# First full version of a hand-synchronised layernorm + selective-scan + int4/LoRA feed-forward layer, software-pipelined over four batch rows on all five engines

A Trainium2 kernel in raw Bass, reviewed for correctness before it was run.

## The reference

~~~python
import numpy as np
import jax
import jax.numpy as jnp
def _softmax(x, axis=-1):
    return jax.nn.softmax(x, axis=axis)
def _gelu(x):
    return jax.nn.gelu(x, approximate=True)
def _silu(x):
    return jax.nn.silu(x)
def _sigmoid(x):
    return jax.nn.sigmoid(x)
def _layernorm(x, axis=-1, eps=1e-05):
    m = jnp.mean(x, axis=axis, keepdims=True)
    v = jnp.var(x, axis=axis, keepdims=True)
    return (x - m) / jnp.sqrt(v + eps)
def _scatter_add(tgt, idx, src, axis=0):
    return tgt.at[idx].add(src)
def _segment_sum(src, seg, n):
    return jax.ops.segment_sum(src, seg, n)
kernel_name = 'mk_prb_d1_jaxref_r4_2d08ed'
def setup_inputs(seed: int=0):
    np.random.seed(seed)
    _w = jnp.asarray
    def _L0_attn_setup():
        import jax, jax.numpy as jnp
        import numpy as np
        D, STATE, CONV = (256, 16, 4)
        B_, L_ = (8, 512)
        def _ssm_forward(x, conv_w, conv_b, Wd, bd, Wb, Wc, log_a, Wg, bg, Wo, bo):
            b, l, d = x.shape
            xt = jnp.transpose(x, (0, 2, 1))
            xc = jax.lax.conv_general_dilated(xt, conv_w, window_strides=(1,), padding=[(CONV - 1, 0)], feature_group_count=d, dimension_numbers=('NCH', 'OIH', 'NCH'))
            xc = jnp.transpose(xc + conv_b[None, :, None], (0, 2, 1))
            xc = jax.nn.silu(xc)
            delta = jax.nn.softplus(jnp.einsum('bld,ed->ble', xc, Wd) + bd)
            Bm = jnp.einsum('bld,nd->bln', xc, Wb)
            Cm = jnp.einsum('bld,nd->bln', xc, Wc)
            A = -jnp.exp(log_a)
            def step(h, inputs):
                dt, bt, ct, xt_ = inputs
                decay = jnp.exp(A[None] * dt[:, :, None])
                inp = dt[:, :, None] * xt_[:, :, None] * bt[:, None, :]
                h = decay * h + inp
                y = jnp.einsum('bdn,bn->bd', h, ct)
                return (h, y)
            h0 = jnp.zeros((b, d, STATE), dtype=x.dtype)
            seq = (jnp.moveaxis(delta, 1, 0), jnp.moveaxis(Bm, 1, 0), jnp.moveaxis(Cm, 1, 0), jnp.moveaxis(xc, 1, 0))
            _, ys = jax.lax.scan(step, h0, seq)
            y = jnp.moveaxis(ys, 0, 1)
            gate = jax.nn.sigmoid(jnp.einsum('bld,ed->ble', x, Wg) + bg)
            return jnp.einsum('bld,ed->ble', y * gate, Wo) + bo
        key = jax.random.key(seed)
        ks = jax.random.split(key, 12)
        s = 0.02
        return {'x': jax.random.normal(ks[0], (B_, L_, D), dtype=jnp.float32), 'conv_w': jax.random.normal(ks[1], (D, 1, CONV), dtype=jnp.float32) * s, 'conv_b': jnp.zeros((D,), dtype=jnp.float32), 'Wd': jax.random.normal(ks[2], (D, D), dtype=jnp.float32) * s, 'bd': jnp.zeros((D,), dtype=jnp.float32), 'Wb': jax.random.normal(ks[3], (STATE, D), dtype=jnp.float32) * s, 'Wc': jax.random.normal(ks[4], (STATE, D), dtype=jnp.float32) * s, 'log_a': jnp.log(jnp.tile(jnp.linspace(1.0, STATE, STATE, dtype=jnp.float32), (D, 1))), 'Wg': jax.random.normal(ks[5], (D, D), dtype=jnp.float32) * s, 'bg': jnp.zeros((D,), dtype=jnp.float32), 'Wo': jax.random.normal(ks[6], (D, D), dtype=jnp.float32) * s, 'bo': jnp.zeros((D,), dtype=jnp.float32)}
    _L0_attn_in = _L0_attn_setup()
    def _L0_ffn_setup():
        import jax, jax.numpy as jnp
        import numpy as np
        INT4_QMAX = 7.0
        def simulate_quantize_int4(w):
            scale = jnp.max(jnp.abs(w)) / INT4_QMAX
            q = jnp.clip(jnp.round(w / scale), -8.0, 7.0)
            return q * scale
        key = jax.random.key(seed)
        k_x, k_w, k_bias, k_a, k_b = jax.random.split(key, 5)
        d_in, features, rank = (256, 256, 16)
        x = jax.random.normal(k_x, (4, 2048, d_in), dtype=jnp.float32)
        kernel = jax.random.normal(k_w, (d_in, features), dtype=jnp.float32)
        bias = jax.random.normal(k_bias, (features,), dtype=jnp.float32)
        a = jax.random.normal(k_a, (d_in, rank), dtype=jnp.float32) * (1.0 / np.sqrt(d_in))
        b = jax.random.normal(k_b, (rank, features), dtype=jnp.float32) * 0.01
        return {'x': x, 'kernel': kernel, 'bias': bias, 'a': a, 'b': b}
    _L0_ffn_in = _L0_ffn_setup()
    _d = {'L0_attn_x': _L0_attn_in['x'], 'L0_attn_conv_w': _L0_attn_in['conv_w'], 'L0_attn_conv_b': _L0_attn_in['conv_b'], 'L0_attn_Wd': _L0_attn_in['Wd'], 'L0_attn_bd': _L0_attn_in['bd'], 'L0_attn_Wb': _L0_attn_in['Wb'], 'L0_attn_Wc': _L0_attn_in['Wc'], 'L0_attn_log_a': _L0_attn_in['log_a'], 'L0_attn_Wg': _L0_attn_in['Wg'], 'L0_attn_bg': _L0_attn_in['bg'], 'L0_attn_Wo': _L0_attn_in['Wo'], 'L0_attn_bo': _L0_attn_in['bo'], 'L0_ffn_kernel': _L0_ffn_in['kernel'], 'L0_ffn_bias': _L0_ffn_in['bias'], 'L0_ffn_a': _L0_ffn_in['a'], 'L0_ffn_b': _L0_ffn_in['b']}
    _x0 = _d['L0_attn_x']
    _d['L0_attn_x'] = jax.random.normal(jax.random.fold_in(jax.random.key(seed), 1), (4, 1024, 256), dtype=_x0.dtype)
    del _x0
    return _d
def reference(L0_attn_x, L0_attn_conv_w, L0_attn_conv_b, L0_attn_Wd, L0_attn_bd, L0_attn_Wb, L0_attn_Wc, L0_attn_log_a, L0_attn_Wg, L0_attn_bg, L0_attn_Wo, L0_attn_bo, L0_ffn_kernel, L0_ffn_bias, L0_ffn_a, L0_ffn_b):
    def _L0_attn_ref(x, conv_w, conv_b, Wd, bd, Wb, Wc, log_a, Wg, bg, Wo, bo):
        import jax, jax.numpy as jnp
        import numpy as np
        D, STATE, CONV = (256, 16, 4)
        B_, L_ = (8, 512)
        def _ssm_forward(x, conv_w, conv_b, Wd, bd, Wb, Wc, log_a, Wg, bg, Wo, bo):
            b, l, d = x.shape
            xt = jnp.transpose(x, (0, 2, 1))
            xc = jax.lax.conv_general_dilated(xt, conv_w, window_strides=(1,), padding=[(CONV - 1, 0)], feature_group_count=d, dimension_numbers=('NCH', 'OIH', 'NCH'))
            xc = jnp.transpose(xc + conv_b[None, :, None], (0, 2, 1))
            xc = jax.nn.silu(xc)
            delta = jax.nn.softplus(jnp.einsum('bld,ed->ble', xc, Wd) + bd)
            Bm = jnp.einsum('bld,nd->bln', xc, Wb)
            Cm = jnp.einsum('bld,nd->bln', xc, Wc)
            A = -jnp.exp(log_a)
            def step(h, inputs):
                dt, bt, ct, xt_ = inputs
                decay = jnp.exp(A[None] * dt[:, :, None])
                inp = dt[:, :, None] * xt_[:, :, None] * bt[:, None, :]
                h = decay * h + inp
                y = jnp.einsum('bdn,bn->bd', h, ct)
                return (h, y)
            h0 = jnp.zeros((b, d, STATE), dtype=x.dtype)
            seq = (jnp.moveaxis(delta, 1, 0), jnp.moveaxis(Bm, 1, 0), jnp.moveaxis(Cm, 1, 0), jnp.moveaxis(xc, 1, 0))
            _, ys = jax.lax.scan(step, h0, seq)
            y = jnp.moveaxis(ys, 0, 1)
            gate = jax.nn.sigmoid(jnp.einsum('bld,ed->ble', x, Wg) + bg)
            return jnp.einsum('bld,ed->ble', y * gate, Wo) + bo
        return _ssm_forward(x, conv_w, conv_b, Wd, bd, Wb, Wc, log_a, Wg, bg, Wo, bo)
    def _L0_ffn_ref(x, kernel, bias, a, b):
        import jax, jax.numpy as jnp
        import numpy as np
        INT4_QMAX = 7.0
        def simulate_quantize_int4(w):
            scale = jnp.max(jnp.abs(w)) / INT4_QMAX
            q = jnp.clip(jnp.round(w / scale), -8.0, 7.0)
            return q * scale
        w = simulate_quantize_int4(kernel)
        y = jnp.einsum('bsd,df->bsf', x, w) + bias
        lora = jnp.einsum('bsr,rf->bsf', jnp.einsum('bsd,dr->bsr', x, a), b)
        return y + lora
    x = L0_attn_x
    xn = _layernorm(x, axis=-1)
    x = x + _L0_attn_ref(xn, L0_attn_conv_w, L0_attn_conv_b, L0_attn_Wd, L0_attn_bd, L0_attn_Wb, L0_attn_Wc, L0_attn_log_a, L0_attn_Wg, L0_attn_bg, L0_attn_Wo, L0_attn_bo) + _L0_ffn_ref(xn, L0_ffn_kernel, L0_ffn_bias, L0_ffn_a, L0_ffn_b)
    return x
_drawn_inputs = setup_inputs
def setup_inputs(seed=0):
    import zlib
    import numpy as np
    out = dict(_drawn_inputs(seed))
    spreads = {'L0_attn_conv_b': (0.0, 0.8),
     'L0_attn_bd': (0.0, 0.8),
     'L0_attn_bg': (0.0, 0.8),
     'L0_attn_bo': (0.0, 0.8)}
    factors = {'L0_attn_conv_w': 8.0,
     'L0_attn_Wd': 8.0,
     'L0_attn_Wb': 8.0,
     'L0_attn_Wc': 8.0,
     'L0_attn_log_a': 8.0,
     'L0_attn_Wg': 8.0,
     'L0_attn_Wo': 8.0,
     'L0_ffn_a': 8.0,
     'L0_ffn_b': 8.0}
    for name, (base, spread) in spreads.items():
        noise = np.random.default_rng([zlib.crc32(name.encode()), seed]).standard_normal(out[name].shape)
        drawn = base * np.exp(spread * noise) if base else spread * noise
        out[name] = jnp.asarray(drawn.astype(out[name].dtype))
    for name, factor in factors.items():
        out[name] = (out[name] * factor).astype(out[name].dtype)
    return out
~~~

## The kernel

A first version; none has passed the check yet.

The kernel computes x + SSM(LN(x)) + FFN(LN(x)) for four rows of 1024 tokens, keeping 64 channels × 2 states on the partitions and running each recurrence as one flattened 2×1024 scan. While one row is scanned, the front end of the next row (norm, transpose, conv, softplus, B/C projection) and the output product of the previous row fill the gaps on each engine. B and C are split into three bf16 parts so that a 0/1 selection matmul broadcasts them without loss. The int4 quantiser is refined to a correctly rounded quotient, and the LoRA product is folded into the same weight.

~~~python
from contextlib import ExitStack
import concourse.bass as bass
from concourse import mybir
ALU = mybir.AluOpType
ACT = mybir.ActivationFunctionType
AX = mybir.AxisListType
F32 = mybir.dt.float32
BF16 = mybir.dt.bfloat16
RMAX = bass.bass_isa.ReduceOp.max
P = 128
ROUND = 12582912.0
SPLIT = 6144.0
QMAX = 7.0
EPS = 1e-5
FRONT_ORDER = [("T", 0, 0), ("T", 0, 1), ("V", 0, 0), ("V", 0, 1), ("Z", 0, 0), ("Z", 0, 1),
               ("T", 1, 0), ("T", 1, 1), ("X", 0, 0), ("V", 1, 0), ("V", 1, 1),
               ("Z", 1, 0), ("Z", 1, 1), ("X", 1, 0)]
FRONT_USES = len(FRONT_ORDER)
STATS_STEP = (0, 2)
T_STEP = (1, 3)
V_STEP = (2, 4)
Z_STEP = (3, 5)
X_STEP = (4, 6)
EXTRAS = {3: [("E", 0)], 5: [("E", 1)], 6: [("E", 2), ("G", 0), ("G", 1)],
          7: [("E", 3), ("G", 2), ("G", 3)]}
def build_layer(nc, x, conv_w, conv_b, Wd, bd, Wb, Wc, log_a, Wg, bg, Wo, bo, kern, bias, a, b_, out):
    NB, L, D = x.shape
    STATE = Wb.shape[0]
    TAPS = conv_w.shape[2]
    RANK = a.shape[1]
    PAD = TAPS - 1
    HALVES = D // P
    BLOCKS = 2 * HALVES
    STEPS = STATE // 2
    TILES = 2 * STEPS
    CH = 512
    CHUNKS = L // CH
    TT = CH // P
    RING = 4
    PARTS = 3
    BCR = 2 * STATE
    assert HALVES == 2 and CHUNKS == 2 and STATE == 16 and BCR == 32
    def front_no(row, kind, k, i):
        return FRONT_USES * row + FRONT_ORDER.index((kind, k, i))
    def extras(step, has_out):
        return [e for e in EXTRAS.get(step, []) if has_out or e[0] == "G"]
    def side_no(row, step, what, has_out):
        n = 0
        for s in range(step):
            n += 2 + len(extras(s, has_out))
        n += ([("C", 0), ("C", 1)] + extras(step, has_out)).index(what)
        per = 2 * STEPS + 8
        return n if not has_out else per * row - 4 + n
    LAST_OUT = (2 * STEPS + 8) * NB - 4
    def tile_no(row, i):
        return TILES * row + i
    with ExitStack() as ctx:
        def sb(name, shape, dt=F32):
            return ctx.enter_context(nc.sbuf_tensor(name, shape, dt))
        def pb(name, shape, dt=F32):
            return ctx.enter_context(nc.psum_tensor(name, shape, dt))
        def sem(name):
            return ctx.enter_context(nc.semaphore(name))
        dt_rep = sb("dt_rep", [P, 2, BLOCKS, L])
        u_rep = sb("u_rep", [P, 2, BLOCKS, L])
        bc_parts = sb("bc_parts", [PARTS * BCR, 2, L], BF16)
        c_sb = sb("c_sb", [P, 2, L])
        xnT_front = sb("xnT_front", [P, HALVES, PAD + L])
        xnT_gate = sb("xnT_gate", [P, HALVES, L])
        xnT_out = sb("xnT_out", [P, HALVES, L])
        decay = sb("decay", [P, 2, 2, L])
        hbuf = sb("hbuf", [P, RING, 2, L])
        yg = sb("yg", [P, HALVES, L])
        xin = sb("xin", [P, TT, D])
        xh = sb("xh", [P, HALVES, CH])
        xc = sb("xc", [P, HALVES, CH])
        sp_log = sb("sp_log", [P, HALVES, CH])
        sp_lin = sb("sp_lin", [P, HALVES, CH])
        bc_rest = sb("bc_rest", [2 * BCR, CH])
        xres = sb("xres", [P, 2, 2, D])
        WdT = sb("WdT", [P, HALVES, D])
        WgT = sb("WgT", [P, HALVES, D])
        WoT = sb("WoT", [P, HALVES, D])
        Wff = sb("Wff", [P, HALVES, D])
        WbcT = sb("WbcT", [P, HALVES, PARTS, BCR])
        taps = sb("taps", [P, HALVES * TAPS, P])
        ident = sb("ident", [P, P])
        sum_n2 = sb("sum_n2", [P, 64])
        pick = sb("pick", [PARTS * BCR, BCR, 64], BF16)
        bias_parts = sb("bias_parts", [P, 2, D], BF16)
        ones = sb("ones", [P, P], BF16)
        a_col = sb("a_col", [P, BLOCKS, STEPS])
        bd_col = sb("bd_col", [P, HALVES])
        bg_col = sb("bg_col", [P, HALVES])
        cb_col = sb("cb_col", [P, HALVES])
        cw_col = sb("cw_col", [P, HALVES, TAPS])
        stats = sb("stats", [P, TT, 6])
        mv = sb("mv", [P, TT, 2])
        var_eps = sb("var_eps", [P, TT])
        neg_mean = sb("neg_mean", [P, TT])
        minus_half = sb("minus_half", [P, TT])
        rstd = sb("rstd", [P, TT])
        nmr = sb("nmr", [P, TT])
        mx = sb("mx", [P, 4])
        scale_hi = sb("scale_hi", [P, 1], BF16)
        scale = sb("scale", [P, 8])
        h0 = hbuf[:, 0].rearrange("p s l -> p (s l)")
        wd_nat = h0[:, 0:512].rearrange("p (h d) -> p h d", h=2)
        wg_nat = h0[:, 512:1024].rearrange("p (h d) -> p h d", h=2)
        wo_nat = h0[:, 1024:1536].rearrange("p (h d) -> p h d", h=2)
        h1 = hbuf[:, 1].rearrange("p s l -> p (s l)")
        wbc_nat = h1[0:BCR, 0:D]
        kern_nat = h1[:, 512:1024]
        quant = h1[:, 1024:1536]
        h2 = hbuf[:, 2].rearrange("p s l -> p (s l)")
        a_nat = h2[:, 0:HALVES * RANK].rearrange("p (h r) -> p h r", h=HALVES)
        b_nat = h2[0:RANK, 512:512 + D]
        aT = h2[0:RANK, 1024:1024 + D]
        la_nat = h2[:, 1536:1536 + BLOCKS * STATE].rearrange("p (k n) -> p k n", k=BLOCKS)
        pick_f = h2[0:PARTS * BCR, 1664:1664 + BCR]
        q_hi = h1[:, 1536:2048]
        h3 = hbuf[:, 3].rearrange("p s l -> p (s l)")
        brow = h3[:, 0:D]
        brow2 = h3[:, D:2 * D]
        b_hi = h3[:, 512:512 + D // 2].bitcast(BF16)
        b_mid = h3[:, 768:768 + D // 2].bitcast(BF16)
        b_rest = h3[:, 1024:1024 + D]
        b_rest2 = h3[:, 1280:1280 + D]
        q_lo = h3[:, 1536:2048]
        q_res = hbuf[:, 0, 1, 512:1024]
        y_ps = pb("y_ps", [P, HALVES, L])
        b_ps = pb("b_ps", [P, L])
        side = pb("side", [P, CH])
        front = pb("front", [P, CH])
        y_bank = y_ps[:].rearrange("p h (c t) -> p (h c) t", t=CH)
        w_loaded = sem("w_loaded")
        ident_made = sem("ident_made")
        pool_memsets = sem("pool_memsets")
        dve_chain = sem("dve_chain")
        absmax_all = sem("absmax_all")
        absmax_own = sem("absmax_own")
        w_transposed = sem("w_transposed")
        w_evicted = sem("w_evicted")
        aT_evicted = sem("aT_evicted")
        ab_made = sem("ab_made")
        a_exp = sem("a_exp")
        dve_setup = sem("dve_setup")
        x_loaded = sem("x_loaded")
        ln_stats = sem("ln_stats")
        ln_link = sem("ln_link")
        rstd_ready = sem("rstd_ready")
        nmr_ready = sem("nmr_ready")
        xn_ready = sem("xn_ready")
        front_filled = sem("front_filled")
        front_drained = sem("front_drained")
        xc_ready = sem("xc_ready")
        sp_abs = sem("sp_abs")
        sp_exp = sem("sp_exp")
        sp_ready = sem("sp_ready")
        dt_ready = sem("dt_ready")
        u_ready = sem("u_ready")
        bc_hi = sem("bc_hi")
        bc_mid = sem("bc_mid")
        bc_ready = sem("bc_ready")
        dt_spread = sem("dt_spread")
        u_spread = sem("u_spread")
        gate_copied = sem("gate_copied")
        out_copied = sem("out_copied")
        b_filled = sem("b_filled")
        side_filled = sem("side_filled")
        side_drained = sem("side_drained")
        decay_ready = sem("decay_ready")
        inp_ready = sem("inp_ready")
        h_ready = sem("h_ready")
        prod_ready = sem("prod_ready")
        summed = sem("summed")
        y_gated = sem("y_gated")
        xres_loaded = [sem(f"xres_loaded{i}") for i in range(2)]
        out_stored = [sem(f"out_stored{i}") for i in range(2)]
        DT_DMAS = 16 * 4 * CHUNKS
        x_chunk = x.rearrange("b (c t p) d -> b c p t d", p=P, c=CHUNKS)
        x_pair = x.rearrange("b (j t p) d -> b j p t d", p=P, t=2)
        out_pair = out.rearrange("b (j t p) d -> b j p t d", p=P, t=2)
        block = ctx.enter_context(nc.Block())
        @block.sync
        def _(sp):
            def load_x(row, k):
                if k == 1:
                    sp.wait_ge(front_filled, front_no(row, "T", 0, 1) + 1)
                elif row > 0:
                    sp.wait_ge(front_filled, front_no(row - 1, "T", 1, 1) + 1)
                sp.dma_start(xin[:], x_chunk[row, k]).then_inc(x_loaded, 16)
            def spread(row, k, par):
                for made, ready, rep, done in ((sp_lin, dt_ready, dt_rep, dt_spread),
                                               (sp_log, u_ready, u_rep, u_spread)):
                    sp.wait_ge(ready, HALVES * (CHUNKS * row + k + 1))
                    for blk in range(2):
                        for n2 in range(2):
                            dst = rep[64 * n2:64 * n2 + 64, par, blk:blk + 3:2, k * CH:(k + 1) * CH]
                            sp.dma_start(dst, made[64 * blk:64 * blk + 64]).then_inc(done, 16)
            def copy_gate(row):
                sp.wait_ge(front_drained, front_no(row, "T", 1, 1) + 1)
                for k in range(CHUNKS):
                    sp.dma_start(xnT_gate[:, :, k * CH:(k + 1) * CH],
                                 xnT_front[:, :, PAD + k * CH:PAD + (k + 1) * CH]).then_inc(gate_copied, 16)
            def load_res(row, j):
                n = 2 * row + j // 2
                if n > 0:
                    sp.wait_ge(out_stored[j % 2], 16 * n)
                sp.dma_start(xres[:, j % 2], x_pair[row, j]).then_inc(xres_loaded[j % 2], 16)
            def store(row, j, n):
                sp.wait_ge(side_drained, n + 1)
                sp.dma_start(out_pair[row, j], xres[:, j % 2]).then_inc(out_stored[j % 2], 16)
            def batch(b, has_front, has_out):
                if has_front:
                    load_x(b + 1, 0)
                if has_out:
                    load_res(b - 1, 0)
                    load_res(b - 1, 1)
                if has_front:
                    load_x(b + 1, 1)
                if has_out:
                    store(b - 1, 0, side_no(b, 3, ("E", 0), True))
                    load_res(b - 1, 2)
                if has_front:
                    spread(b + 1, 0, (b + 1) % 2)
                if has_out:
                    store(b - 1, 1, side_no(b, 5, ("E", 1), True))
                    load_res(b - 1, 3)
                if has_front:
                    spread(b + 1, 1, (b + 1) % 2)
                if has_out:
                    store(b - 1, 2, side_no(b, 6, ("E", 2), True))
                    store(b - 1, 3, side_no(b, 7, ("E", 3), True))
                    sp.wait_ge(side_filled, side_no(b, 7, ("E", 3), True) + 1)
                sp.wait_ge(gate_copied, 32 * (b + 1))
                sp.dma_start(xnT_out[:], xnT_gate[:]).then_inc(out_copied, 16)
                if has_front:
                    sp.wait_ge(side_filled, side_no(b, 7, ("G", 3), has_out) + 1)
                    sp.wait_ge(out_copied, 16 * (b + 1))
                    copy_gate(b + 1)
            load_x(0, 0)
            wd2 = [w.rearrange("(h p) d -> p h d", p=P) for w in (Wd, Wg, Wo)]
            sp.dma_start(wd_nat, wd2[0]).then_inc(w_loaded, 16)
            sp.dma_start(wg_nat, wd2[1]).then_inc(w_loaded, 16)
            sp.dma_start(wo_nat, wd2[2]).then_inc(w_loaded, 16)
            sp.dma_start(wbc_nat[0:STATE, :], Wb).then_inc(w_loaded, 16)
            sp.dma_start(wbc_nat[STATE:BCR, :], Wc).then_inc(w_loaded, 16)
            sp.dma_start(cw_col[:], conv_w.rearrange("(h p) o k -> p h (o k)", p=P)).then_inc(w_loaded, 16)
            for col, vec in ((cb_col, conv_b), (bd_col, bd), (bg_col, bg)):
                sp.dma_start(col[:], vec.rearrange("(h p) -> p h", p=P),
                             allow_slow_non_contiguous=True).then_inc(w_loaded, 16)
            sp.dma_start(kern_nat.rearrange("p (h f) -> p h f", h=HALVES),
                         kern.rearrange("(h p) f -> p h f", p=P)).then_inc(w_loaded, 16)
            sp.dma_start(a_nat, a.rearrange("(h p) r -> p h r", p=P)).then_inc(w_loaded, 16)
            sp.dma_start(b_nat, b_).then_inc(w_loaded, 16)
            for n2 in range(2):
                sp.dma_start(la_nat[64 * n2:64 * n2 + 64],
                             log_a.rearrange("(k p) n -> p k n", p=64)).then_inc(w_loaded, 16)
            sp.dma_start(brow, bo.rearrange("(o d) -> o d", o=1).broadcast_to([P, D])).then_inc(w_loaded, 16)
            sp.dma_start(brow2, bias.rearrange("(o d) -> o d", o=1).broadcast_to([P, D])).then_inc(w_loaded, 16)
            load_x(0, 1)
            spread(0, 0, 0)
            spread(0, 1, 0)
            copy_gate(0)
            for b in range(NB):
                batch(b, b < NB - 1, b > 0)
            for j in range(2):
                load_res(NB - 1, j)
            for j in range(4):
                store(NB - 1, j, LAST_OUT + j)
                if j < 2:
                    load_res(NB - 1, j + 2)
            for s in out_stored:
                sp.wait_ge(s, 16 * 2 * NB)
        W_DMAS = 16
        @block.gpsimd
        def _(pool):
            nc.gpsimd.memset(ident[:], 0.0).then_inc(pool_memsets, 1)
            pool.wait_ge(pool_memsets, 1)
            nc.gpsimd.affine_select(out=ident[:], in_=ident[:], compare_op=ALU.not_equal, fill=1.0, base=0,
                                    pattern=[[-1, P]], channel_multiplier=1).then_inc(ident_made, 1)
            nc.gpsimd.memset(xnT_front[:, :, 0:PAD], 0.0).then_inc(pool_memsets, 1)
            nc.gpsimd.memset(decay[:, :, :, 0:1], 0.0).then_inc(pool_memsets, 1)
            nc.gpsimd.memset(minus_half[:], -0.5).then_inc(pool_memsets, 1)
            pool.wait_ge(pool_memsets, 4)
            pool.wait_ge(absmax_own, 1)
            nc.gpsimd.partition_all_reduce(mx[:, 3:4], mx[:, 2:3], P, RMAX).then_inc(absmax_all, 1)
            def inv_std(row, k):
                c = CHUNKS * row + k
                pool.wait_ge(ln_stats, c + 1)
                if c > 0:
                    pool.wait_ge(xn_ready, c)
                nc.gpsimd.tensor_tensor(rstd[:], var_eps[:], minus_half[:], ALU.pow).then_inc(rstd_ready, 1)
                pool.wait_ge(rstd_ready, c + 1)
                nc.gpsimd.tensor_tensor(nmr[:], neg_mean[:], rstd[:], ALU.mult).then_inc(nmr_ready, 1)
            def delta_and_u(row, k):
                c = CHUNKS * row + k
                for h in range(HALVES):
                    pool.wait_ge(sp_ready, HALVES * c + h + 1)
                    nc.gpsimd.tensor_tensor(sp_lin[:, h], sp_lin[:, h], sp_log[:, h],
                                            ALU.add).then_inc(dt_ready, 1)
                for h in range(HALVES):
                    pool.wait_ge(dt_ready, HALVES * c + h + 1)
                    pool.wait_ge(xc_ready, HALVES * c + h + 1)
                    nc.gpsimd.tensor_tensor(sp_log[:, h], sp_lin[:, h], xc[:, h],
                                            ALU.mult).then_inc(u_ready, 1)
            def times_c(row, m, p, has_out):
                t = tile_no(row, 2 * m + p)
                if p == 0:
                    pool.wait_ge(side_drained, side_no(row, m, ("C", 1), has_out) + 1)
                pool.wait_ge(h_ready, t + 1)
                tile = hbuf[:, (2 * m + p) % RING]
                nc.gpsimd.tensor_tensor(tile, tile, c_sb[:, m % 2].unsqueeze(1).broadcast_to([P, 2, L]),
                                        ALU.mult).then_inc(prod_ready, 1)
            def batch(b, has_front, has_out):
                for m in range(STEPS):
                    for k in range(CHUNKS):
                        if has_front and X_STEP[k] == m:
                            delta_and_u(b + 1, k)
                        if has_front and STATS_STEP[k] == m:
                            inv_std(b + 1, k)
                    for p in range(HALVES):
                        times_c(b, m, p, has_out)
            inv_std(0, 0)
            delta_and_u(0, 0)
            inv_std(0, 1)
            delta_and_u(0, 1)
            for b in range(NB):
                batch(b, b < NB - 1, b > 0)
        @block.scalar
        def _(act):
            def norm(row, k):
                c = CHUNKS * row + k
                act.wait_ge(nmr_ready, c + 1)
                for tt in range(TT):
                    ins = nc.scalar.activation(xin[:, tt], xin[:, tt], ACT.Identity,
                                               bias=nmr[:, tt:tt + 1], scale=rstd[:, tt:tt + 1])
                ins.then_inc(xn_ready, 1)
            def evict_T(row, k):
                for h in range(HALVES):
                    if h == 0 and row > 0:
                        act.wait_ge(gate_copied, 32 * row)
                    act.wait_ge(front_filled, front_no(row, "T", k, h) + 1)
                    nc.scalar.copy(xnT_front[:, h, PAD + k * CH:PAD + (k + 1) * CH],
                                   front[:]).then_inc(front_drained, 1)
            def conv_act(row, k):
                c = CHUNKS * row + k
                if c > 0:
                    act.wait_ge(u_ready, HALVES * c)
                for h in range(HALVES):
                    act.wait_ge(front_filled, front_no(row, "V", k, h) + 1)
                    nc.scalar.activation(xh[:, h], front[:], ACT.Identity, bias=cb_col[:, h:h + 1])
                    nc.scalar.activation(xc[:, h], front[:], ACT.Tanh,
                                         bias=cb_col[:, h:h + 1]).then_inc(front_drained, 1)
            def softplus(row, k):
                c = CHUNKS * row + k
                if c > 0:
                    act.wait_ge(dt_spread, 64 * c)
                    act.wait_ge(u_spread, 64 * c)
                for h in range(HALVES):
                    act.wait_ge(front_filled, front_no(row, "Z", k, h) + 1)
                    nc.scalar.activation(sp_log[:, h], front[:], ACT.Abs,
                                         bias=bd_col[:, h:h + 1]).then_inc(sp_abs, 1)
                    nc.scalar.activation(sp_lin[:, h], front[:], ACT.Relu,
                                         bias=bd_col[:, h:h + 1]).then_inc(front_drained, 1)
                for h in range(HALVES):
                    act.wait_ge(sp_abs, HALVES * c + h + 1)
                    nc.scalar.activation(sp_log[:, h], sp_log[:, h], ACT.Exp, scale=-1.0).then_inc(sp_exp, 1)
                for h in range(HALVES):
                    act.wait_ge(sp_exp, HALVES * c + h + 1)
                    nc.scalar.activation(sp_log[:, h], sp_log[:, h], ACT.Ln, bias=1.0).then_inc(sp_ready, 1)
            def bc_high(row, k, par):
                act.wait_ge(front_filled, front_no(row, "X", k, 0) + 1)
                nc.scalar.copy(bc_parts[:, par, k * CH:(k + 1) * CH], front[0:PARTS * BCR]).then_inc(bc_hi, 1)
            def make_decay(row, par, m, p):
                i = 2 * m + p
                t = tile_no(row, i)
                if i == 0:
                    act.wait_ge(dt_spread, DT_DMAS * (row + 1))
                if t >= 2:
                    act.wait_ge(h_ready, t - 1)
                for blk in range(2):
                    kb = 2 * p + blk
                    ins = nc.scalar.activation(decay[:, i % 2, blk, 1:L], dt_rep[:, par, kb, 1:L], ACT.Exp,
                                               scale=a_col[:, kb, m:m + 1])
                ins.then_inc(decay_ready, 1)
            def copy_c(row, m, c, has_out):
                if c == 0 and tile_no(row, 2 * m) >= 4:
                    act.wait_ge(prod_ready, tile_no(row, 2 * (m - 2) + 1) + 1)
                act.wait_ge(side_filled, side_no(row, m, ("C", c), has_out) + 1)
                nc.scalar.copy(c_sb[:, m % 2, c * CH:(c + 1) * CH], side[:]).then_inc(side_drained, 1)
            def gate(row, g, has_out):
                c, h = divmod(g, 2)
                act.wait_ge(side_filled, side_no(row, 6 + c, ("G", g), has_out) + 1)
                nc.scalar.activation(yg[:, h, c * CH:(c + 1) * CH], side[:], ACT.Tanh, scale=0.5,
                                     bias=bg_col[:, h:h + 1]).then_inc(side_drained, 1)
            def batch(b, has_front, has_out):
                par = b % 2
                for m in range(STEPS):
                    make_decay(b, par, m, 0)
                    copy_c(b, m, 0, has_out)
                    make_decay(b, par, m, 1)
                    copy_c(b, m, 1, has_out)
                    if has_front:
                        for k in range(CHUNKS):
                            if T_STEP[k] == m:
                                norm(b + 1, k)
                        for k in range(CHUNKS):
                            if Z_STEP[k] == m:
                                softplus(b + 1, k)
                            if X_STEP[k] == m:
                                bc_high(b + 1, k, (b + 1) % 2)
                        for k in range(CHUNKS):
                            if T_STEP[k] == m:
                                evict_T(b + 1, k)
                            if V_STEP[k] == m:
                                conv_act(b + 1, k)
                    for kind, g in extras(m, has_out):
                        if kind == "G":
                            gate(b, g, has_out)
            act.wait_ge(w_loaded, 16 * W_DMAS)
            for n2 in range(2):
                src = la_nat[64 * n2:64 * n2 + 64].rearrange("p k (m n) -> p k m n", n=2)[:, :, :, n2]
                ins = nc.scalar.activation(a_col[64 * n2:64 * n2 + 64], src, ACT.Exp)
            ins.then_inc(a_exp, 1)
            act.wait_ge(w_transposed, 1)
            for j, w in enumerate((WdT, WgT)):
                nc.scalar.copy(w[:].rearrange("p h d -> p (h d)"), y_bank[:, j]).then_inc(w_evicted, 1)
            nc.scalar.mul(WoT[:].rearrange("p h d -> p (h d)"), y_bank[:, 2], 0.5).then_inc(w_evicted, 1)
            act.wait_ge(dve_setup, 1)
            norm(0, 0)
            evict_T(0, 0)
            conv_act(0, 0)
            softplus(0, 0)
            norm(0, 1)
            evict_T(0, 1)
            bc_high(0, 0, 0)
            conv_act(0, 1)
            softplus(0, 1)
            bc_high(0, 1, 0)
            for b in range(NB):
                batch(b, b < NB - 1, b > 0)
        @block.vector
        def _(dve):
            chain = [0]
            def link(ins):
                chain[0] += 1
                ins.then_inc(dve_chain, 1)
                dve.wait_ge(dve_chain, chain[0])
            def norm_stats(row, k):
                c = CHUNKS * row + k
                dve.wait_ge(x_loaded, 16 * (c + 1))
                for tt in range(TT):
                    ins = nc.vector.bn_stats(stats[:, tt], xin[:, tt])
                ins.then_inc(ln_link, 1)
                dve.wait_ge(ln_link, 2 * c + 1)
                for tt in range(TT):
                    ins = nc.vector.bn_aggr(mv[:, tt], stats[:, tt])
                ins.then_inc(ln_link, 1)
                dve.wait_ge(ln_link, 2 * c + 2)
                nc.vector.tensor_scalar(var_eps[:], mv[:, :, 1], EPS, None, ALU.add)
                nc.vector.tensor_scalar(neg_mean[:], mv[:, :, 0], -1.0, None, ALU.mult).then_inc(ln_stats, 1)
            def silu(row, k):
                for h in range(HALVES):
                    dve.wait_ge(front_drained, front_no(row, "V", k, h) + 1)
                    nc.vector.scalar_tensor_tensor(out=xc[:, h], in0=xc[:, h], scalar=1.0, in1=xh[:, h],
                                                   op0=ALU.add, op1=ALU.mult).then_inc(xc_ready, 1)
            def bc_split(row, k, par):
                c = CHUNKS * row + k
                cols = slice(k * CH, (k + 1) * CH)
                dve.wait_ge(bc_hi, c + 1)
                nc.vector.tensor_tensor(bc_rest[:], front[0:2 * BCR], bc_parts[0:2 * BCR, par, cols],
                                        ALU.subtract).then_inc(front_drained, 1)
                dve.wait_ge(front_drained, front_no(row, "X", k, 0) + 1)
                nc.vector.tensor_copy(bc_parts[0:2 * BCR, par, cols], bc_rest[:]).then_inc(bc_mid, 1)
                dve.wait_ge(bc_mid, c + 1)
                nc.vector.tensor_tensor(bc_parts[0:BCR, par, cols], bc_rest[0:BCR],
                                        bc_parts[0:BCR, par, cols], ALU.subtract).then_inc(bc_ready, 1)
            def times_b(row, par, m, p):
                i = 2 * m + p
                t = tile_no(row, i)
                if i == 0:
                    dve.wait_ge(u_spread, DT_DMAS * (row + 1))
                if p == 0:
                    dve.wait_ge(b_filled, STEPS * row + m + 1)
                if t >= RING:
                    dve.wait_ge(summed, t - RING + 1)
                nc.vector.tensor_tensor(hbuf[:, i % RING], u_rep[:, par, 2 * p:2 * p + 2],
                                        b_ps[:].unsqueeze(1).broadcast_to([P, 2, L]),
                                        ALU.mult).then_inc(inp_ready, 1)
            def scan(row, m, p):
                i = 2 * m + p
                t = tile_no(row, i)
                dve.wait_ge(inp_ready, t + 1)
                dve.wait_ge(decay_ready, t + 1)
                tile = hbuf[:, i % RING].rearrange("p s l -> p (s l)")
                nc.vector.tensor_tensor_scan(tile, decay[:, i % 2].rearrange("p s l -> p (s l)"), tile, 0.0,
                                             ALU.mult, ALU.add).then_inc(h_ready, 1)
            def gate_y(row, has_out):
                dve.wait_ge(side_drained, side_no(row, 7, ("G", 3), has_out) + 1)
                for h in range(HALVES):
                    dve.wait_ge(summed, TILES * (row + 1) - 1 + h)
                    nc.vector.scalar_tensor_tensor(out=yg[:, h], in0=yg[:, h], scalar=1.0, in1=y_ps[:, h],
                                                   op0=ALU.add, op1=ALU.mult).then_inc(y_gated, 1)
            def add_residual(row, j, filled):
                dve.wait_ge(side_filled, filled)
                dve.wait_ge(xres_loaded[j % 2], 16 * (2 * row + j // 2 + 1))
                io = xres[:, j % 2].rearrange("p t d -> p (t d)")
                nc.vector.tensor_tensor(io, side[:], io, ALU.add).then_inc(side_drained, 1)
            def batch(b, has_front, has_out):
                par = b % 2
                for m in range(STEPS):
                    for p in range(HALVES):
                        times_b(b, par, m, p)
                    if has_front:
                        for k in range(CHUNKS):
                            if V_STEP[k] == m:
                                silu(b + 1, k)
                            if X_STEP[k] == m:
                                bc_split(b + 1, k, (b + 1) % 2)
                            if STATS_STEP[k] == m:
                                norm_stats(b + 1, k)
                    scan(b, m, 0)
                    for kind, j in extras(m, has_out):
                        if kind == "E":
                            add_residual(b - 1, j, side_no(b, m, ("E", j), True) + 1)
                    scan(b, m, 1)
                    if m == 1 and has_out:
                        gate_y(b - 1, b > 1)
            nc.vector.memset(ones[:], 1.0)
            nc.vector.memset(bias_parts[:], 0.0)
            dve.wait_ge(w_loaded, 16 * W_DMAS)
            nc.vector.tensor_reduce(mx[:, 0:1], kern_nat, AX.X, ALU.max)
            nc.vector.tensor_reduce(mx[:, 1:2], kern_nat, AX.X, ALU.min).then_inc(dve_chain, 1)
            chain[0] += 1
            dve.wait_ge(dve_chain, chain[0])
            nc.vector.scalar_tensor_tensor(out=mx[:, 2:3], in0=mx[:, 1:2], scalar=-1.0, in1=mx[:, 0:1],
                                           op0=ALU.mult, op1=ALU.max).then_inc(absmax_own, 1)
            nc.vector.tensor_scalar(cb_col[:], cb_col[:], 0.5, None, ALU.mult)
            nc.vector.tensor_scalar(bg_col[:], bg_col[:], 0.5, None, ALU.mult)
            link(nc.vector.tensor_scalar(cw_col[:], cw_col[:], 0.5, None, ALU.mult))
            dve.wait_ge(a_exp, 1)
            nc.vector.tensor_scalar(a_col[:], a_col[:], -1.0, None, ALU.mult).then_inc(dve_setup, 1)
            norm_stats(0, 0)
            dve.wait_ge(ident_made, 1)
            for h in range(HALVES):
                for k in range(TAPS):
                    n = h * TAPS + k
                    ins = nc.vector.tensor_scalar(taps[:, n], ident[:], cw_col[:, h, k:k + 1], None, ALU.mult)
            ins.then_inc(dve_setup, 1)
            nc.vector.tensor_tensor(sum_n2[:], ident[:, 0:64], ident[:, 64:128], ALU.add)
            link(nc.vector.tensor_tensor(pick_f, ident[0:96, 0:32], ident[0:96, 32:64], ALU.add))
            link(nc.vector.tensor_tensor(pick_f, pick_f, ident[0:96, 64:96], ALU.add))
            nc.vector.tensor_copy(pick[:], pick_f.unsqueeze(2).broadcast_to([PARTS * BCR, BCR, 64]))
            dve.wait_ge(w_transposed, 1)
            for part in range(PARTS):
                ins = nc.vector.tensor_copy(WbcT[:, :, part],
                                            y_bank[:, 3, 0:HALVES * BCR].rearrange("p (h r) -> p h r", h=HALVES))
            ins.then_inc(dve_setup, 1)
            nc.vector.tensor_copy(aT, y_bank[0:RANK, 3, 128:128 + D]).then_inc(aT_evicted, 1)
            silu(0, 0)
            norm_stats(0, 1)
            dve.wait_ge(absmax_all, 1)
            s0, s_hi, s_lo, s_res, s_q, s_inv, ns_hi, ns_lo = (scale[:, i:i + 1] for i in range(8))
            link(nc.vector.tensor_scalar(s0, mx[:, 3:4], 1.0 / QMAX, None, ALU.mult))
            link(nc.vector.tensor_copy(scale_hi[:], s0))
            link(nc.vector.tensor_tensor(s_lo, s0, scale_hi[:], ALU.subtract))
            link(nc.vector.scalar_tensor_tensor(out=s_res, in0=scale_hi[:], scalar=-QMAX, in1=mx[:, 3:4],
                                                op0=ALU.mult, op1=ALU.add))
            link(nc.vector.scalar_tensor_tensor(out=s_res, in0=s_lo, scalar=-QMAX, in1=s_res,
                                                op0=ALU.mult, op1=ALU.add))
            link(nc.vector.scalar_tensor_tensor(out=s_q, in0=s_res, scalar=1.0 / QMAX, in1=s0,
                                                op0=ALU.mult, op1=ALU.add))
            link(nc.vector.reciprocal(s_inv, s_q))
            link(nc.vector.tensor_copy(scale_hi[:], s_q))
            link(nc.vector.tensor_tensor(ns_lo, scale_hi[:], s_q, ALU.subtract))
            link(nc.vector.tensor_scalar(ns_hi, scale_hi[:], -1.0, None, ALU.mult))
            link(nc.vector.tensor_scalar(s_hi, s_q, -1.0, None, ALU.mult))
            link(nc.vector.tensor_scalar(quant, kern_nat, s_inv, None, ALU.mult))
            link(nc.vector.tensor_scalar(q_hi, quant, SPLIT, None, ALU.add))
            link(nc.vector.tensor_scalar(q_hi, q_hi, -SPLIT, None, ALU.add))
            link(nc.vector.tensor_tensor(q_lo, quant, q_hi, ALU.subtract))
            link(nc.vector.scalar_tensor_tensor(out=q_res, in0=q_hi, scalar=ns_hi, in1=kern_nat,
                                                op0=ALU.mult, op1=ALU.add))
            link(nc.vector.scalar_tensor_tensor(out=q_res, in0=q_hi, scalar=ns_lo, in1=q_res,
                                                op0=ALU.mult, op1=ALU.add))
            link(nc.vector.scalar_tensor_tensor(out=q_res, in0=q_lo, scalar=s_hi, in1=q_res,
                                                op0=ALU.mult, op1=ALU.add))
            link(nc.vector.scalar_tensor_tensor(out=quant, in0=q_res, scalar=s_inv, in1=quant,
                                                op0=ALU.mult, op1=ALU.add))
            link(nc.vector.tensor_scalar(quant, quant, ROUND, None, ALU.add))
            link(nc.vector.tensor_scalar(quant, quant, -ROUND, -QMAX - 1.0, ALU.add, ALU.max))
            link(nc.vector.tensor_scalar(quant, quant, QMAX, s_q, ALU.min, ALU.mult))
            dve.wait_ge(ab_made, 1)
            nc.vector.tensor_tensor(Wff[:].rearrange("p h d -> p (h d)"), quant, side[:], ALU.add)
            link(nc.vector.tensor_tensor(brow, brow, brow2, ALU.add))
            link(nc.vector.tensor_copy(b_hi, brow))
            link(nc.vector.tensor_tensor(b_rest, brow, b_hi, ALU.subtract))
            link(nc.vector.tensor_copy(b_mid, b_rest))
            link(nc.vector.tensor_tensor(b_rest2, b_rest, b_mid, ALU.subtract))
            for part, src in enumerate((b_hi, b_mid, b_rest2)):
                r = slice(32 * part, 32 * part + 1)
                ins = nc.vector.tensor_copy(bias_parts[r], src[r].unsqueeze(1).broadcast_to([1, 2, D]))
            ins.then_inc(dve_setup, 1)
            bc_split(0, 0, 0)
            silu(0, 1)
            bc_split(0, 1, 0)
            dve.wait_ge(w_evicted, 3)
            dve.wait_ge(dve_setup, 4)
            for b in range(NB):
                batch(b, b < NB - 1, b > 0)
            gate_y(NB - 1, True)
            for j in range(4):
                add_residual(NB - 1, j, LAST_OUT + j + 1)
        @block.tensor
        def _(pe):
            def front_free(row, kind, k, i):
                n = front_no(row, kind, k, i)
                if n > 0:
                    pe.wait_ge(front_drained, n)
            def transposes(row, k):
                pe.wait_ge(xn_ready, CHUNKS * row + k + 1)
                for h in range(HALVES):
                    front_free(row, "T", k, h)
                    for tt in range(TT):
                        ins = nc.tensor.transpose(front[:, tt * P:(tt + 1) * P], xin[:, tt, h * P:(h + 1) * P],
                                                  ident[:])
                    ins.then_inc(front_filled, 1)
            def conv(row, k):
                for h in range(HALVES):
                    front_free(row, "V", k, h)
                    for j in range(TAPS):
                        ins = nc.tensor.matmul(front[:], taps[:, h * TAPS + j],
                                               xnT_front[:, h, k * CH + j:k * CH + j + CH],
                                               start=(j == 0), stop=(j == TAPS - 1))
                    ins.then_inc(front_filled, 1)
            def delta(row, k):
                pe.wait_ge(xc_ready, HALVES * (CHUNKS * row + k + 1))
                for e in range(HALVES):
                    front_free(row, "Z", k, e)
                    for h in range(HALVES):
                        ins = nc.tensor.matmul(front[:], WdT[:, h, e * P:(e + 1) * P], xc[:, h],
                                               start=(h == 0), stop=(h == HALVES - 1))
                    ins.then_inc(front_filled, 1)
            def proj_bc(row, k):
                front_free(row, "X", k, 0)
                for h in range(HALVES):
                    ins = nc.tensor.matmul(front[0:PARTS * BCR], WbcT[:, h].rearrange("p a r -> p (a r)"),
                                           xc[:, h], start=(h == 0), stop=(h == HALVES - 1))
                ins.then_inc(front_filled, 1)
            def fill_b(row, par, m):
                if m == 0:
                    pe.wait_ge(bc_ready, CHUNKS * (row + 1))
                if row + m > 0:
                    pe.wait_ge(inp_ready, tile_no(row, 2 * m))
                for c in range(CHUNKS):
                    ins = nc.tensor.matmul(b_ps[:, c * CH:(c + 1) * CH],
                                           pick[:, 2 * m:2 * m + 2].rearrange("r a q -> r (a q)"),
                                           bc_parts[:, par, c * CH:(c + 1) * CH], start=True, stop=True)
                ins.then_inc(b_filled, 1)
            def side_free(n):
                if n > 0:
                    pe.wait_ge(side_drained, n)
            def fill_c(row, par, m, c, has_out):
                side_free(side_no(row, m, ("C", c), has_out))
                nc.tensor.matmul(side[:], pick[:, STATE + 2 * m:STATE + 2 * m + 2].rearrange("r a q -> r (a q)"),
                                 bc_parts[:, par, c * CH:(c + 1) * CH],
                                 start=True, stop=True).then_inc(side_filled, 1)
            def sum_states(row, i):
                m, p = divmod(i, 2)
                if i == 0 and row > 0:
                    pe.wait_ge(y_gated, HALVES * row)
                pe.wait_ge(prod_ready, tile_no(row, i) + 1)
                for c in range(CHUNKS):
                    for blk in range(2):
                        ins = nc.tensor.matmul(y_ps[64 * blk:64 * blk + 64, p, c * CH:(c + 1) * CH], sum_n2[:],
                                               hbuf[:, i % RING, blk, c * CH:(c + 1) * CH],
                                               start=(m == 0), stop=(m == STEPS - 1))
                ins.then_inc(summed, 1)
            def out_product(row, j, n):
                if j == 0:
                    pe.wait_ge(y_gated, HALVES * (row + 1))
                    pe.wait_ge(out_copied, 16 * (row + 1))
                side_free(n)
                nc.tensor.matmul(side[:], ones[:], bias_parts[:].rearrange("p t d -> p (t d)"),
                                 start=True, stop=False)
                for tt in range(2):
                    tok = slice((2 * j + tt) * P, (2 * j + tt + 1) * P)
                    for src, w in ((xnT_out, Wff), (yg, WoT)):
                        for h in range(HALVES):
                            ins = nc.tensor.matmul(side[:, tt * D:(tt + 1) * D], src[:, h, tok], w[:, h],
                                                   start=False, stop=(tt == 1 and w is WoT and h == HALVES - 1))
                ins.then_inc(side_filled, 1)
            def gate(row, g, has_out):
                c, e = divmod(g, 2)
                if g == 0:
                    pe.wait_ge(gate_copied, 32 * (row + 1))
                side_free(side_no(row, 6 + c, ("G", g), has_out))
                for h in range(HALVES):
                    ins = nc.tensor.matmul(side[:], WgT[:, h, e * P:(e + 1) * P],
                                           xnT_gate[:, h, c * CH:(c + 1) * CH],
                                           start=(h == 0), stop=(h == HALVES - 1))
                ins.then_inc(side_filled, 1)
            def batch(b, has_front, has_out):
                par = b % 2
                for m in range(STEPS):
                    fill_b(b, par, m)
                    for c in range(CHUNKS):
                        fill_c(b, par, m, c, has_out)
                    for i in (2 * m - 4, 2 * m - 3):
                        if i >= 0:
                            sum_states(b, i)
                        elif has_out:
                            sum_states(b - 1, i + TILES)
                    if has_front:
                        for k in range(CHUNKS):
                            if Z_STEP[k] == m:
                                delta(b + 1, k)
                            if X_STEP[k] == m:
                                proj_bc(b + 1, k)
                        for k in range(CHUNKS):
                            if T_STEP[k] == m:
                                transposes(b + 1, k)
                            if V_STEP[k] == m:
                                conv(b + 1, k)
                    for kind, n in extras(m, has_out):
                        if kind == "E":
                            out_product(b - 1, n, side_no(b, m, ("E", n), True))
                        else:
                            gate(b, n, has_out)
            pe.wait_ge(w_loaded, 16 * W_DMAS)
            pe.wait_ge(ident_made, 1)
            for j, nat in enumerate((wd_nat, wg_nat, wo_nat)):
                for h in range(HALVES):
                    for e in range(HALVES):
                        nc.tensor.transpose(y_bank[:, j, h * D + e * P:h * D + (e + 1) * P],
                                            nat[:, e, h * P:(h + 1) * P], ident[:])
            for h in range(HALVES):
                nc.tensor.transpose(y_bank[:, 3, h * BCR:(h + 1) * BCR], wbc_nat[:, h * P:(h + 1) * P],
                                    ident[0:BCR, 0:BCR])
            for h in range(HALVES):
                ins = nc.tensor.transpose(y_bank[0:RANK, 3, 128 + h * P:128 + (h + 1) * P], a_nat[:, h],
                                          ident[:])
            ins.then_inc(w_transposed, 1)
            transposes(0, 0)
            pe.wait_ge(aT_evicted, 1)
            for h in range(HALVES):
                ins = nc.tensor.matmul(side[:, h * D:(h + 1) * D], aT[:, h * P:(h + 1) * P], b_nat,
                                       start=True, stop=True)
            ins.then_inc(ab_made, 1)
            pe.wait_ge(pool_memsets, 3)
            pe.wait_ge(dve_setup, 3)
            conv(0, 0)
            pe.wait_ge(w_evicted, 3)
            delta(0, 0)
            transposes(0, 1)
            proj_bc(0, 0)
            conv(0, 1)
            delta(0, 1)
            proj_bc(0, 1)
            pe.wait_ge(dve_setup, 4)
            for b in range(NB):
                batch(b, b < NB - 1, b > 0)
            for i in range(TILES - 4, TILES):
                sum_states(NB - 1, i)
            for j in range(4):
                out_product(NB - 1, j, LAST_OUT + j)
_INS = ['L0_attn_x', 'L0_attn_conv_w', 'L0_attn_conv_b', 'L0_attn_Wd', 'L0_attn_bd', 'L0_attn_Wb', 'L0_attn_Wc',
        'L0_attn_log_a', 'L0_attn_Wg', 'L0_attn_bg', 'L0_attn_Wo', 'L0_attn_bo', 'L0_ffn_kernel', 'L0_ffn_bias',
        'L0_ffn_a', 'L0_ffn_b']
def kernel(**inputs):
    import numpy as _np
    import concourse.bacc as _bacc
    from concourse import mybir as _mybir
    from concourse.bass_utils import run_bass_kernel_spmd as _run
    nc = _bacc.Bacc("TRN2", target_bir_lowering=False, num_devices=1)
    arrays, args = {}, []
    for name in _INS:
        v = _np.ascontiguousarray(inputs[name])
        arrays[f"in_{name}_dram"] = v
        args.append(nc.dram_tensor(f"in_{name}_dram", v.shape, _mybir.dt.from_np(v.dtype), kind="ExternalInput").ap())
    shape = inputs['L0_attn_x'].shape
    args.append(nc.dram_tensor("out_0_dram", shape, _mybir.dt.float32, kind="ExternalOutput").ap())
    build_layer(nc, *args)
    r = _run(nc, [arrays], core_ids=[0])
    return r.results[0]["out_0_dram"]
~~~

## The check

The check is the build for the chip, then a run in the instruction-level simulator with its race detector on. The run must end, and the outputs must be finite and agree with the reference within bounds. The ways it can end:

A. it passes
B. a data race: two accesses to the same memory (SBUF, PSUM or DRAM) that nothing orders, a PSUM bank conflict among them
C. a semaphore race: a wait that different increments can meet, or an increment or clear that is not ordered with a wait and can change what the wait sees
D. deadlock or hang: instructions wait on each other for ever, whether the build finds the cycle, the simulator stops, or the run times out
E. NaN or inf turns up in an output or on the way
F. wrong values: finite, but they differ from the reference by more than the check allows
G. a read of memory that was never written or still holds another tile's data, or an access out of bounds
H. the build refuses the kernel: no space, an operand or instruction that the hardware rules do not allow, or a check of the builder such as low-precision accumulation
I. the chip stops the program with an error

## The review, before the run

**Space.** The large buffers are `dt_rep`, `u_rep` and `hbuf` at 32 KiB each and `decay` at 16 KiB. All SBUF tensors sum to about 206,300 bytes per partition, against roughly 212,990 usable (SBUF page of the Trainium skill). PSUM is 4+2+1+1 = 8 banks, exactly full.

**`side` bank.** A batch uses it 20 times without outputs and 24 times with them. `per * row - 4 + n` gives starts 0, 20, 44, 68, and `LAST_OUT` is 92. PE order (C0, C1, extras) matches the index list. ACT and DVE both increment `side_drained`, but each fill waits for the full earlier count, so the increments are serial. The first `fill_c` has no drain wait. `pe.wait_ge(dve_setup, 4)` orders it after the `Wff` read.

**`front` bank.** There are 14 uses per row. The step tables give T0 V0 Z0 T1 X0 V1 Z1 X1 on PE, and ACT and DVE follow it. For X, ACT reads first and signals only `bc_hi`; DVE reads next and drains. The two never read the bank together.

**`hbuf` ring.** `times_b` waits `summed >= t-3`; product and sum follow `h_ready` and `prod_ready`. Setup scratch slices do not overlap. Before reuse, DVE has waited on `w_transposed`, `ab_made` and `a_exp`.

**`decay`, `c_sb`, `b_ps`.** ACT waits `h_ready >= t-1`, so scan t-2 is done. `copy_c` waits for products of step m-2, across rows too (m=0 gives 16·row-2). `fill_b` waits `inp_ready` = 2m plus earlier tiles. Column 0 of `decay` is zeroed by Pool; DVE is ordered after it through PE's `pool_memsets` wait and the front chain.

**`yg`.** Gates 0 and 1 overwrite tokens 0–511 at step 6. Outputs 2 and 3 read only tokens 512–1023. Gates 2 and 3 follow output 3 in the `side` order. Safe, though tight.

**`xnT_*`.** `evict_T` waits `gate_copied`, `copy_gate` waits G3 and `out_copied`, and the out copy waits E3. Conv chunk 0 reads columns 0–514, which chunk 1's eviction does not touch.

**`y_ps`.** `gate_y` waits 15 then 16 sums, and half 0 and half 1 lie in different banks. The next row's first sum waits `y_gated`. The two `blk` groups share a bank but occupy different quadrants, so `start` in one leaves the other's written-bits alone (PSUM page of the Trainium skill).

**DMA counts.** `w_loaded` has 16 transfers, matching `W_DMAS`. Spread gives 64 per chunk, and chunk c+1 cannot be issued before chunk c's total is waited for. `xres_loaded` and `out_stored` are split by parity and end at 128.

**Same-engine dependences.** DVE setup uses `link`. Norm, softplus, `bc_split`, scan, `inv_std` and `delta_and_u` each wait on their producer's semaphore.

**Deadlock.** Tightest points: E0 at step 3 needs ACT's `norm`, `softplus` and `evict_T`, which need only scans of step 2. `conv_act(b+1,1)` at step 4 needs Pool's `delta_and_u`, which sits at the start of Pool's step 4. `softplus(b+1,1)` needs `spread(b+1,0)`, queued behind store E0, already drained in step 3. No cycle found.

**Numerics.** silu and sigmoid via half-tanh match the halved taps, `cb_col`, `bg_col` and `WoT`. Softplus is relu + ln(1+exp(-|z|)). `log_a`·8 makes A as large as -4.3e9, and exp then underflows cleanly to 0. `q_hi` has 14 bits and `scale_hi` 8, so their product is exact. Conv padding, weight transposes and channel maps (kb = 2h+blk) agree with the reference.

**Operand rules.** No DVE instruction has two PSUM inputs, Pool never touches PSUM, and paired SBUF inputs start at the same partition.

**Least trust.** `out_product` opens one 512-column bf16 group and closes it with a `stop` on only the second 256 columns. `stop` has no effect on chip data, but a builder or simulator check could object. Builder signatures used positionally (`tensor_reduce`, `partition_all_reduce`, Pool `ALU.pow`) come next.

Chances: A 70%, B 7%, C 2%, D 4%, E 2%, F 5%, G 2%, H 7%, I 1%.

Forecast: A

## The result

The version passed the check.

## Why

The build accepted the kernel, and the simulated run ended without a race report and with values inside the bounds. No earlier try and no run with a part removed is shown, so what follows is read from the code, and every slip named is not run.

**The `hbuf` ring.** Tile t reuses the slot of tile t-4. `dve.wait_ge(summed, t - RING + 1)` asks for t-3 sums, and the last of those is tile t-4. At step m the tensor engine sums tiles 2m-4 and 2m-3, after a `fill_b` that waits for tile 2m-1's input product and two `fill_c` calls whose drain waits reach back to scans no later than step m-1. That product needed the sum of tile 2m-5, made one step earlier, so this path closes no cycle. A count one lower would let `times_b` overwrite a tile still being summed.

**The flattened scan.** One scan covers both 1024-long blocks. `decay[:, :, :, 0:1]` is zeroed once and `make_decay` writes only `1:L`, so the state restarts at index 1024. Pool waits `pool_memsets` 4 before the reduction that raises `absmax_all`, and the vector engine waits on that, so the zeros precede the first scan. An Exp over `0:L` would carry block 0's last state into block 1.

**Deadlock.** On the vector engine `silu` and `bc_split` come before `scan(b, m, 0)`. On the scalar engine `make_decay(b, par, m, 1)` comes before `conv_act` and `bc_high`. The vector engine thus waits for scalar work that sits behind two `make_decay` calls. These wait for `h_ready` at t-1, that is tiles 2m-2 and 2m-1, both scanned in step m-1. With a single `decay` buffer, `make_decay` for the second tile would wait for `scan(b, m, 0)`, and step 2 would lock; steps 4 and 6 hold the same kind of wait.

**`front` and `xc`.** The step tables give T0, V0, Z0, T1, X0, V1, Z1, X1, which matches `FRONT_ORDER`. The X-before-V order in step 4 also protects `xc`: `proj_bc` of chunk 0 is issued before `conv` of chunk 1, and `conv_act` overwrites `xc` only after that conv. Its `u_ready` wait covers Pool's read.

**`side`.** Uses per batch are 20, 24, 24 and 24, so `LAST_OUT` is 92. Every later fill waits for the full earlier drain count, so increments from two engines stay in one order. Leaving out the `- 4` would shift every later wait.

**Row-parity buffers.** `spread(b+1)` writes the half that row b-1 read. The `dt_ready` and `u_ready` counts follow scalar and vector work placed after row b-1's last reads. `bc_high` waits for an X product issued after row b-1's last `bc_parts` reads.

**PSUM sums.** Each `y_ps` bank holds two long accumulation groups, on partitions 0–63 and 64–127. They share no quadrant, so one group's `start` cannot clear the other's bits.

**B and C.** Three copies of the 32 rows become low, mid and high bf16 parts in rows 0–31, 32–63 and 64–95. `pick` adds them. Dropping the parts would leave a single bf16 rounding on B and C.

The evidence does not settle how near the error comes to the bound, nor whether the quantiser refinement and the three-way splits were needed to pass.

## On a chip

The pass does not show that the chip's Exp, Ln and Tanh agree with the simulator's. The Trainium skill's "ScalarE: Activation LUTs" page gives exp a table budget of 400 ULP. Nothing shown covers the accuracy of Pool's `ALU.pow` on the chip.

## The review in hindsight

The forecast was right. What decided it was putting numbers on the counts: starts 0, 20, 44 and 68 for `side`, 14 `front` uses per row, 16 weight loads, and 16·row-2 for `c_sb` at the row boundary. Many of the waits were then matched to the last access they must cover.

The coverage had gaps. The review never closed the reuse of `dt_rep`, `u_rep` and `bc_parts` by row parity, of `xin` between chunks, or of `xc` while `proj_bc` of the earlier chunk may still read it. All of these hold, but the reason lies in transitive order, which deserves a line each.

The deadlock paragraph missed the edge where `silu` and `bc_split` stand before `scan(b, m, 0)`. Without the second `decay` buffer that edge would close a cycle.

For column 0 of `decay` it cited a long path through the tensor engine. `pool.wait_ge(pool_memsets, 4)` followed by `dve.wait_ge(absmax_all, 1)` is the direct one. The place it trusted least, the single `stop` in `out_product`, drew no objection.

## What to carry to other kernels

In a hand-synchronised pipeline, write the use order of each shared bank as each engine's program produces it, and compare it with the function that turns a use into a semaphore count, including the first and last trips. For every buffer that alternates by parity, name the last reader of the old contents and the chain of waits that reaches the new writer. When one engine does side work before its main step, check that no producer of that side work waits for the main step. Accumulation groups open together in one PSUM bank need separate 32-partition quadrants if each begins with `start`.
